# A change to a kernel

A Trainium2 kernel in Tile. Each change is traced through the code before it is run; then its result is given, and at the end why.

## The inputs

The reference program's inputs, by name, type and shape:

~~~text
L0_attn_x: float32 [8, 512, 512]
L0_attn_w_attn: float32 [512, 1536]
L0_attn_b_attn: float32 [1536]
L0_attn_w_proj: float32 [512, 512]
L0_attn_b_proj: float32 [512]
L0_ffn_w_fc: float32 [2048, 512]
L0_ffn_w_proj: float32 [512, 2048]
~~~

## The kernel

This version passes the check below. Parts that the changes do not touch are left out, as marked.

~~~python
from contextlib import ExitStack
import concourse.bass as bass
import concourse.tile as tile
from concourse import mybir
from concourse.bass import ts
from concourse.masks import make_causal_mask, make_identity
from concourse._compat import with_exitstack
F32 = mybir.dt.float32
F32R = mybir.dt.float32r
F16 = mybir.dt.float16
BF16 = mybir.dt.bfloat16
I32 = mybir.dt.int32
AF = mybir.ActivationFunctionType
# ... lines 14 to 20 stand in the diff
THETA = 10000.0
EPS_LN = 1e-5
# ... lines 23 to 32 stand in the diff
    tc: tile.TileContext,
    x: bass.AP,
    w_attn: bass.AP,
    b_cols: bass.AP,
    w_proj: bass.AP,
    b_proj: bass.AP,
    w_fcT: bass.AP,
    w_outT: bass.AP,
    rope: bass.AP,
    rope_cols: bass.AP,
    out: bass.AP,
):
    nc = tc.nc
    B, T, E = x.shape
    FF = w_fcT.shape[1]
    NT = T // P
    NE = E // P
    NF = FF // P
# ... lines 51 to 62 stand in the diff
    small = ctx.enter_context(tc.tile_pool(name="small", bufs=3))
    ps_sc = ctx.enter_context(tc.tile_pool(name="ps_sc", bufs=2, space=PSUM))
    ps_mm = ctx.enter_context(tc.tile_pool(name="ps_mm", bufs=4, space=PSUM))
    def row_tile():
        return rowp.tile([P, 512], F32, tag="row", name="row")
    def mm_tile():
        return ps_mm.tile([P, 512], F32, tag="mm", name="mm")
    def sc_tile():
        return ps_sc.tile([P, 2, 512], F32, tag="sc", name="sc")
    def tiny(n=1, name="tiny"):
        return small.tile([P, n], F32, tag=f"{name}{n}", name=name)
    def f(ap):
        return ap.bitcast(F32)
    ident = const.tile([P, P], F32)
    make_identity(nc, ident)
    ident_r = const.tile([P, P], F32R)
    nc.vector.tensor_copy(ident_r, ident)
    ident_b = const.tile([P, P], BF16)
    make_identity(nc, ident_b)
    mask_b = const.tile([P, P], BF16)
    make_causal_mask(nc, mask_b, mask_val=MASKED)
    ones = const.tile([P, P], F32)
    nc.gpsimd.memset(ones, 1.0)
    mhalf = const.tile([P, 1], F32)
# ... lines 87 to 94 stand in the diff
        mv = tiny(2, "mv")
        for j, r in enumerate(rows):
# ... lines 97 to 110 stand in the diff
    cs = x1p.tile([P, 2, E // 2], F32, tag="x1", name="cs")
    def qk_biases():
        n = 2 * NE
        t = tiny(n, "bt")
        nc.vector.tensor_tensor(bqk, bcol[:, 0:n], rcol[:, 0:n], ALU.mult)
        nc.vector.tensor_tensor(t, bcol[:, n : 2 * n], rcol[:, n : 2 * n], ALU.mult)
        nc.vector.tensor_tensor(bqk, bqk, t, ALU.add)
    def rotate(dst, w, c, s, eng):
        wv = w.rearrange("p s (f two) -> p s f two", two=2)
        dv = dst.rearrange("p s (f two) -> p s f two", two=2)
        a, bb = wv[:, :, :, 0], wv[:, :, :, 1]
        shape = [P, w.shape[1], w.shape[2] // 2]
        c, s = (t[:, None, :].to_broadcast(shape) for t in (c, s))
        for n, (x1, x2, op) in enumerate(((c, s, ALU.subtract), (s, c, ALU.add))):
            t = pp.tile([P, 2, *shape[1:]], F32, tag="p", name="rope")
# ... lines 126 to 145 stand in the diff
        rot = x1p.tile([P, NE, P], F32, tag="x1", name="rot")
# ... lines 147 to 177 stand in the diff
                vi[:, k : k + 1], ex[0:1, ts(k, P)], ones[0:1, 0:1], start=True, stop=True
            )
        nc.vector.tensor_copy(vinv, vi[:, :NE])
# ... lines 181 to 202 stand in the diff
        nc.sync.dma_start(out=bp_bc, in_=b_proj.partition_broadcast(P))
        add = mm_tile()
        for k in range(NE):
            bv = pp.tile([P, P], F32, tag="p", name="bv")
            nc.vector.tensor_scalar(
                bv, ones, bcol[:, 4 * NE + k : 4 * NE + k + 1], None, ALU.mult
            )
            nc.tensor.matmul(add, bv, raw[:, k, :], start=(k == 0), stop=(k == NE - 1))
# ... lines 211 to 218 stand in the diff
    def pieces(n):
        src = (w_fcT, w_outT)[n].rearrange("(c p) f -> p c f", p=P)
        dst = (wfc, wout)[n]
        for i in range(NF):
            c, f0 = divmod(i * 512, src.shape[2])
            t = tp.tile([P, 512], F32, tag=f"qT8{i % 2}", name="tw")
            nc.sync.dma_start(out=t, in_=src[:, c, f0 : f0 + 512])
            yield i, t, dst[:, c, f0 : f0 + 512]
    tsums = [const.tile([P, NF], F32, tag=f"tsum{n}", name="tsum") for n in range(2)]
    def magnitudes(n):
        for i, t, _ in pieces(n):
            nc.scalar.activation(t, t, AF.Abs, accum_out=tsums[n][:, i : i + 1])
            yield
    def thresholds(n):
        rows = const.tile([P, 1], F32, tag=f"tps{n}", name="tps")
        nc.vector.tensor_reduce(rows, tsums[n], AX.X, ALU.add)
        tot = mm_tile()
        nc.tensor.matmul(tot[:, 0:1], ones, rows, start=True, stop=True)
        inv_n = 1.0 / (E * FF)
        half = const.tile([P, 1], F32, tag=f"thalf{n}", name="thalf")
        nhalf = const.tile([P, 1], F32, tag=f"tnhalf{n}", name="tnhalf")
        gq = const.tile([P, 1], F32, tag=f"tgq{n}", name="tgq")
        nc.vector.tensor_scalar(half, tot[:, 0:1], inv_n, EPS_BIT, ALU.mult, ALU.add)
        nc.vector.tensor_scalar(half, half, 0.5, None, ALU.mult)
        nc.vector.tensor_scalar(nhalf, half, -1.0, None, ALU.mult)
        nc.vector.tensor_scalar(gq, tot[:, 0:1], inv_n, 1.0 / Q_S, ALU.mult, ALU.mult)
        gqs[n], thr[n] = gq, (half, nhalf)
    def ternarize(n):
        for i, t, d in pieces(n):
            half, nhalf = thr[n]
            neg = tp.tile([P, 512], BF16, tag=f"q{i % 2}", name="neg")
            nc.vector.tensor_scalar(neg, t, nhalf, None, ALU.is_lt)
            nc.vector.scalar_tensor_tensor(d, t, half, neg, ALU.is_gt, ALU.subtract)
# ... lines 252 to 291 stand in the diff
                n = 0
                for hw, hx in PASSES:
# ... lines 294 to 301 stand in the diff
                        n += 1
                        if n == 6:
# ... lines 304 to 324 stand in the diff
                        yield
            bias = bqk[:, s * NG + g : s * NG + g + 1]
            hi, lo = (src[:, 1, :], src[:, 0, :]) if s == 0 else (src[:, 2, :], src[:, 3, :])
            nc.scalar.activation(hi, ps, AF.Identity, bias=bias)
            nc.vector.scalar_tensor_tensor(lo, ps, bias, f(hi), ALU.add, ALU.subtract)
            yield
    def stack(u):
        st, src = stacks[u % NST], srcs.pop(u)
        for j in range(2):
            rows = slice((u % 2 * 2 + j) * HD, (u % 2 * 2 + j + 1) * HD)
            for n, sl in enumerate((slice(1, 3), slice(1, 4, 2), slice(0, 3, 2))):
                nc.sync.dma_start(out=f(st[ts(n, HD), j, :, :]), in_=f(src[rows, sl, :]))
        yield
    def maxima(u):
        st, nmx = stacks[u % NST], nmxs[u % 2]
        nm = small.tile([P, NT, 2], F32, tag="nmax", name="nmax")
        for i in range(NT):
            n = (i + 1) * P
            sc = sc_tile()
            for j in range(2):
                nc.tensor.matmul(
                    sc[:, j, : max(n, 256)],
                    st[0:KR, j, 0, ts(i, P)],
                    st[0:KR, j, 1, : max(n, 256)],
                    start=True,
                    stop=False,
                )
# ... lines 352 to 377 stand in the diff
        def key_block(dst, j, c, q0):
            nc.tensor.matmul(
                dst, st[:, j, 1, ts(c, P)], st[:, j, 0, q0 * P :], start=True, stop=False
            )
        for j in range(2):
            ps = sc_tile()
            for c in range(2):
                key_block(ps[:, c, : T - c * P], j, c, c)
                nc.tensor.matmul(ps[:, c, :P], mask_b, ident_b, start=False, stop=True)
            flat = ps.rearrange("p c q -> p (c q)")
            halves.append(exps(flat[:, : 7 * P], [7 * P]))
            yield
        ps = sc_tile()
        for j in range(2):
            key_block(ps[:, j, : 2 * P], j, 3, 2)
            nc.tensor.matmul(ps[:, j, P : 2 * P], mask_b, ident_b, start=False, stop=True)
            key_block(ps[:, j, 2 * P :], j, 2, 2)
            nc.tensor.matmul(ps[:, j, 2 * P : 3 * P], mask_b, ident_b, start=False, stop=True)
        halves.append(exps(ps[:, :, P:], [2, 3 * P]))
        yield
    def weighted(u):
        b, p = divmod(u, NPAIR)
        halves = probs.pop(u)
        if p % 2 == 0:
            ons[b, p // 2] = act1.tile([P, NT, P], F32, tag="on", name="on")
        on = ons[b, p // 2]
        vt = vts[p // 4 * NT : (p // 4 + 1) * NT]
        for j in range(2):
            h = (2 * p + j) % 8
            o = ps_mm.tile([P, NT, 2 * HD + 1], F32, tag="mm", name="o")
            for i in range(NT):
                blocks = []
                for c in range(i + 1):
                    for half in range(2):
                        if c < 2:
                            t = halves[j][half]
                            at = i * P if c == 0 else (3 + i) * P
                        else:
                            t = halves[2][half][:, j, :]
                            at = 0 if c == 3 else (i - 1) * P
                        blocks.append((t[:, at : at + P], vt[c][:, h, :]))
                for n, (pt, v) in enumerate(blocks):
                    nc.tensor.matmul(
                        o[:, i, :], pt, v, start=(n == 0), stop=(n == len(blocks) - 1)
                    )
            rs = tiny(NT, "rs")
            nc.vector.reciprocal(rs, o[:, :, 2 * HD])
            os_ = small.tile([P, NT, HD], F32, tag="os", name="os", bufs=2)
            nc.vector.tensor_reduce(
                os_,
                o[:, :, : 2 * HD].rearrange("p i (a d) -> p i d a", a=2),
                AX.X,
                ALU.add,
            )
# ... lines 432 to 438 stand in the diff
            )
# ... lines 440 to 450 stand in the diff
        nc.gpsimd.tensor_scalar(nm, mv[:, 0:1], -1.0, None, ALU.mult)
        if scale is None:
            inv_sqrt(r, mv[:, 1:2], EPS_LN)
        else:
            nc.gpsimd.tensor_scalar(r, mv[:, 1:2], scale, scale, ALU.mult, ALU.mult)
            inv_sqrt(r, r, EPS_LN)
            nc.gpsimd.tensor_scalar(r, r, scale, None, ALU.mult)
        return nm, r
# ... lines 459 to 470 stand in the diff
                n += 1
# ... lines 472 to 478 stand in the diff
        nc.sync.dma_start(out=x1, in_=x[b, ts(i, P), :])
        nc.gpsimd.tensor_tensor(x1, x1, y, ALU.add)
        x1s[b, i] = x1
        yield
    def scale_of(top):
        s = tiny(name="qs")
        nc.vector.reciprocal(s, top)
        nc.vector.tensor_scalar(s, s, Q_S, None, ALU.mult)
        return s
    def quantised_T(rows, s, q=None, qT=None):
        n = rows.shape[1] // P
        if q is None:
            q = [tp.tile([P, n * P], F16, tag=f"q{h}", name="q") for h in range(2)]
        if qT is None:
            qT = [
                tp.tile([P, n, P], F16, tag=f"qT{n}{h}", name="qT", bufs=1 if n == NE else 2)
                for h in range(2)
            ]
        nc.vector.tensor_scalar(rows, rows, s, Q_S, ALU.mult, ALU.min)
        nc.scalar.copy(q[0], rows)
        nc.vector.scalar_tensor_tensor(q[1], rows, -Q_S, q[0], ALU.max, ALU.subtract)
        for h in range(2):
            nc.sync.dma_start_transpose(out=qT[h], in_=q[h])
        return qT
    ff = {}
    def ff_front(b, c, spare=False):
        x1 = x1s[b, c]
        mv = stats(x1)
        nm = tiny(name="nm")
        nc.vector.tensor_scalar(nm, mv[:, 0:1], -1.0, None, ALU.mult)
        xs = row_tile()
        nc.gpsimd.tensor_scalar(xs, x1, nm, 1.0, ALU.add, ALU.mult)
        top = tiny(name="top")
        nc.vector.tensor_reduce(top, xs, AX.X, ALU.max, apply_absolute_value=True)
        r1, v2, sc = tiny(name="r1"), tiny(name="v2"), tiny(name="fsc")
        inv_sqrt(r1, mv[:, 1:2], EPS_LN)
        nc.gpsimd.tensor_scalar(v2, mv[:, 1:2], r1, r1, ALU.mult, ALU.mult)
        inv_sqrt(v2, v2, EPS_BIT)
        nc.gpsimd.tensor_scalar(sc, top, r1, v2, ALU.mult, ALU.mult)
        nc.gpsimd.tensor_scalar(sc, sc, gqs[0], None, ALU.mult)
        qT = None
        if spare:
            t = act1.tile([P, 2, NE, P], F16, tag="on", name="qT")
            qT = [t[:, half] for half in range(2)]
        ff[b, c] = [quantised_T(xs, scale_of(top), qT=qT), sc]
        yield
    def ff_expand(b, c, spare=False):
# ... lines 526 to 536 stand in the diff
        pss = []
        for o2 in range(2):
            ps = sc_tile()
            pss.append(ps)
            for o1 in range(2):
                o = 2 * o2 + o1
                for n in range(2 * NE):
                    nc.tensor.matmul(
                        ps[:, o1, :],
                        xsT[n // NE][:, n % NE, :],
                        wfc[:, n % NE, ts(o, 512)],
                        start=(n == 0),
                        stop=(n == 2 * NE - 1),
                    )
            nc.scalar.activation(
                h[:, ts(o2, 1024)],
                ps.rearrange("p a f -> p (a f)"),
                AF.Gelu,
                scale=sc,
                accum_out=hsum[:, o2 : o2 + 1],
            )
            yield
        nm = tiny(name="hnm")
        nc.vector.tensor_scalar(nm, hsum[:, 0:1], hsum[:, 1:2], -1.0 / FF, ALU.add, ALU.mult)
        hsq, htop = tiny(2, "hsq"), tiny(2, "htop")
        for o2 in range(2):
            hh = h[:, ts(o2, 1024)]
            nc.gpsimd.tensor_scalar(hh, hh, nm, 1.0, ALU.add, ALU.mult)
            nc.vector.tensor_reduce(
                htop[:, o2 : o2 + 1], hh, AX.X, ALU.max, apply_absolute_value=True
            )
        for o2 in range(2):
            junk = tp.tile([P, 1024], BF16, tag="q0", name="junk")
            nc.scalar.activation(
                junk, h[:, ts(o2, 1024)], AF.Square, accum_out=hsq[:, o2 : o2 + 1]
            )
        top = tiny(name="htop")
        nc.vector.tensor_reduce(top, htop, AX.X, ALU.max)
        s = scale_of(top)
        r, sc = tiny(name="hr"), tiny(name="hsc")
        nc.gpsimd.tensor_scalar(r, hsq[:, 0:1], hsq[:, 1:2], 1.0 / FF, ALU.add, ALU.mult)
        inv_sqrt(r, r, EPS_BIT)
        nc.gpsimd.tensor_scalar(sc, top, r, gqs[1], ALU.mult, ALU.mult)
        yield
        hTs = []
        for o2 in range(2):
            hTs.append(quantised_T(h[:, ts(o2, 1024)], s, q[o2], qT[o2]))
            yield
        ff[b, c] = [hTs, sc]
    def ff_contract(b, c):
        hTs, sc = ff.pop((b, c))
        ps = mm_tile()
        n = 0
        for o2, hT in enumerate(hTs):
            for half in range(2):
                for k in range(NF // 2):
                    nc.tensor.matmul(
                        ps,
                        hT[half][:, k, :],
                        wout[:, o2 * NF // 2 + k, :],
                        start=(n == 0),
                        stop=(n == 2 * NF - 1),
                    )
                    n += 1
                    if n % 4 == 0:
                        yield
        nm, r = norm_coeffs(stats(ps), sc)
        y = row_tile()
        nc.vector.tensor_scalar(y, ps, nm, r, ALU.add, ALU.mult)
        nc.gpsimd.tensor_tensor(y, y, x1s.pop((b, c)), ALU.add)
        nc.sync.dma_start(out=out[b, ts(c, P), :], in_=y)
        yield
    def step(gen):
        return next(gen, None)
    def run(*gens):
        for gen in gens:
            for _ in gen:
                pass
    def weave(main, fill):
        n = 0
        for k, m in enumerate(main):
            step(m)
            while n * len(main) < (k + 1) * len(fill):
                step(fill[n])
                n += 1
    xTs, srcs, probs, ons, oTs, x1s = {}, {}, {}, {}, {}, {}
    NU = B * NPAIR
    idle = iter(())
    def body():
        nc.sync.dma_start(
            out=cs.rearrange("p a f -> p (a f)"),
            in_=rope.rearrange("a f -> (a f)").partition_broadcast(P),
# ... lines 629 to 639 stand in the diff
        QK = queries_keys(0, 0)
        run_some(QK, 4)
        make_qk_weights(1, 1)
        run(QK, stack(0), stack(1), queries_keys(0, 1))
        M, S = idle, maxima(0)
        run_some(S, NT)
        make_v_weights()
        run(values(0, 0))
        T = [ternarize(0), ternarize(1)]
        for u in range(NU):
            b, p = divmod(u, NPAIR)
            M, S = S, maxima(u + 1) if u + 1 < NU else idle
            A = probabilities(u)
            W = weighted(u - 1) if u else idle
            G = gather(*divmod((u - 3) // 2, NG)) if p % 2 and u > 2 else idle
            if u + 2 < NU:
                run(stack(u + 2))
            fill = []
            if p in (1, 3):
                fill += [queries_keys(b, (p + 3) // 2)] * 8
            if p == 4:
                fill += [values(b, 1)] * 8
            if b + 1 < B:
                if p in (5, 7):
                    fill += [queries_keys(b + 1, (p - 5) // 2)] * 8
                if p == 3:
                    X1 = prepare_x(b + 1)
                if p == 4:
                    fill += [X1] * 4
                if p == 6:
                    fill += [values(b + 1, 0)] * 8
            P0 = idle
            if b:
                if p == 1:
                    P0 = project(b - 1, 0)
                if p == 2:
                    for i in range(1, NT):
                        fill += [project(b - 1, i)] * 2
            fb, n = divmod(u - NPAIR - 2, NPAIR)
            X = ff_expand(fb, n // 2) if fb >= 0 and n % 2 == 0 else idle
            C = ff_contract(fb, n // 2) if fb >= 0 and n % 2 else idle
            run_some(M, 1)
            if p:
                run_some(X, 2)
            if fb >= 0 and n % 2 and n < NPAIR - 1:
                run(ff_front(fb, n // 2 + 1))
            if p == 0:
                weave([X, S, X, S, S, A, W, S, A, W, A], fill)
            else:
                weave([S, S, G, S, S, P0, P0, A, W, A, W, A], fill)
            run(P0)
            if p == 1 and b:
                run(ff_front(b - 1, 0))
            if p == 3 and b + 1 < B:
                run_some(X1, 2)
            weave([C] * 8, [])
            run(X, C)
            run(*fill)
            if u < 2:
                run(magnitudes(u))
            if u in (0, 2):
                make_qk_weights(0, u // 2 + 2)
                make_qk_weights(1, u // 2 + 2)
            if u == 3:
                make_proj_weights()
                thresholds(0)
                thresholds(1)
            if 4 <= u < 8:
                run_some(T[(u - 4) // 2], 8)
        tail()
    def run_some(gen, n):
        for _ in range(n):
            step(gen)
    def tail():
        b = B - 1
        X = ff_expand(b - 1, 3)
        W = weighted(NU - 1)
        run(ff_front(b - 1, 3)) if (b - 1, 3) not in ff else None
        weave([X, W, X, W], [])
        run(X)
        run(gather(b, NG - 1), project(b, 0), ff_front(b, 0), project(b, 1), ff_front(b, 1, True))
        run(ff_contract(b - 1, 3), project(b, 2), project(b, 3))
        Xs = [ff_expand(b, c, c % 2 == 1) for c in range(NT)]
# ... lines 723 to 735 left out
):
# ... lines 737 to 739 left out
    freqs = np.float32(THETA) ** -(np.arange(0, HD, 2, dtype=np.float32) / np.float32(HD))
# ... lines 741 to 744 left out
    rope_cols = np.concatenate(
        [np.tile(t.reshape(-1, P).T, (1, 2)) for t in per_column], axis=1
    )
    cols = np.asarray(L0_attn_b_attn).reshape(-1, P).T
    n_qk = cols.shape[1] // 3 * 2
    swapped = cols[:, :n_qk].reshape(P // 2, 2, n_qk)[:, ::-1].reshape(P, n_qk)
    b_cols = np.concatenate([cols[:, :n_qk], swapped, cols[:, n_qk:]], axis=1)
    given = {
# ... lines 753 to 757 left out
        "w_fcT": np.asarray(L0_ffn_w_fc).T,
        "w_outT": np.asarray(L0_ffn_w_proj).T,
# ... lines 760 to 764 left out
    for name, a in given.items():
        a = np.ascontiguousarray(a)
        arrays[f"in_{name}"] = a
        args.append(
            nc.dram_tensor(
                f"in_{name}", a.shape, mybir.dt.from_np(a.dtype), kind="ExternalInput"
            ).ap()
        )
    args.append(nc.dram_tensor("out", given["x"].shape, F32, kind="ExternalOutput").ap())
# ... lines 774 to 777 left out
~~~

## The check

Each version is built for the chip and then run in the instruction-level simulator with its race detector on. The run must end, and the outputs must be finite and agree with the reference within bounds. A version can fail by a data race, a semaphore race, a deadlock, NaN or inf, wrong values, a read of memory that it has not written, or a refusal by the build. The simulator fills memory that was never written with NaN and refuses most reads of bytes that still belong to an earlier tile. Tile gives a tile its slot at its first write; tiles of one tag take their slots in the order in which the code first writes them, while other ready work may be reordered; a deadlock over slots is found when the kernel is built. The race detector takes semaphore waits and drains, with what follows from them, as order. Queue order serves between TensorE's matmuls and transposes, except in the row-tile case below; on another engine it does not order a compute instruction's write after an earlier compute instruction's read, whatever the distance. It also counts as data races, when nothing orders them, two engines on one PSUM bank and 32-partition quadrant, reads included; two matmuls from different row tiles of one tiling mode into one bank and quadrant; and two Pool instructions in which different Q7 cores both read or both write the same 16 partitions, the cores being counted from each operand's start partition. A wait on an engine's compute instruction covers its earlier compute instructions. Most reads of SBUF or PSUM bytes last written under another tensor's name are refused, padding included.

## Change 1, to the kernel above

~~~diff
--- before.py
+++ after.py
@@ -14,7 +14,6 @@
 ALU = mybir.AluOpType
 AX = mybir.AxisListType
 PSUM = bass.MemoryType.PSUM
-DRAM = bass.MemoryType.DRAM
 P = 128
 N_HEAD = 16
 HD = 32
@@ -23,10 +22,12 @@
 EPS_BIT = 1e-6
 Q_B = 128.0
 Q_S = 32768.0
-MASKED = -float(2.0**100)
+MASKED = -float(2.0**126)
+X_S = 2.0**10
+V_S = 2.0**5
 EXP_SHIFT = 5.5
 KR = 3 * HD
-KM = KR + 8
+KM = KR + 16
 @with_exitstack
 def block_kernel(
     ctx: ExitStack,
@@ -51,12 +52,10 @@
     NG = N_HEAD // 4
     NPAIR = N_HEAD // 2
     const = ctx.enter_context(tc.tile_pool(name="const", bufs=1))
-    dram = ctx.enter_context(tc.tile_pool(name="dram", bufs=1, space=DRAM))
-    wp_ = ctx.enter_context(tc.tile_pool(name="wp_", bufs=3))
     x1p = ctx.enter_context(tc.tile_pool(name="x1p", bufs=4))
     act1 = ctx.enter_context(tc.tile_pool(name="act1", bufs=1))
     srcp = ctx.enter_context(tc.tile_pool(name="srcp", bufs=1))
-    hp_ = ctx.enter_context(tc.tile_pool(name="hp", bufs=1))
+    hp_ = ctx.enter_context(tc.tile_pool(name="hp", bufs=2))
     pp = ctx.enter_context(tc.tile_pool(name="pp", bufs=2))
     rowp = ctx.enter_context(tc.tile_pool(name="rowp", bufs=4))
     tp = ctx.enter_context(tc.tile_pool(name="tp", bufs=2))
@@ -87,8 +86,8 @@
     nc.gpsimd.memset(mhalf, -0.5)
     shift = const.tile([P, 1], F32)
     nc.gpsimd.memset(shift, EXP_SHIFT)
-    def inv_sqrt(dst, var, eps):
-        nc.gpsimd.tensor_scalar(dst, var, eps, None, ALU.add)
+    def inv_sqrt(dst, var, eps, times=1.0):
+        nc.gpsimd.tensor_scalar(dst, var, eps, times**-2, ALU.add, ALU.mult)
         nc.gpsimd.tensor_tensor(dst, dst, mhalf, ALU.pow)
     def stats(*rows):
         st = small.tile([P, 4, 6], F32, tag="st", name="st")
@@ -97,14 +96,14 @@
             nc.vector.bn_stats(st[:, j, :], r)
         nc.vector.bn_aggr(mv, st[:, : len(rows), :])
         return mv
-    def split(dst_hi, dst_lo, src):
-        nc.scalar.copy(dst_hi, src)
-        nc.vector.tensor_tensor(dst_lo, src, f(dst_hi), ALU.subtract)
-    def transpose4(rows):
-        tr = mm_tile()
-        for k in range(NE):
-            nc.tensor.transpose(tr[:, ts(k, P)], rows[:, ts(k, P)], ident)
-        return tr
+    def top_of(dst, ps, rows):
+        m = tiny(name="wm")
+        nc.vector.tensor_reduce(m, rows, AX.X, ALU.max, apply_absolute_value=True)
+        nc.tensor.matmul(ps, ones, m, start=True, stop=True)
+        nc.vector.tensor_scalar(dst, ps, 2.0**-34, None, ALU.max)
+        nc.vector.tensor_scalar(
+            dst.bitcast(I32), dst.bitcast(I32), 0x7F800000, None, ALU.bitwise_and
+        )
     bcol = const.tile([P, 5 * NE], F32)
     rcol = const.tile([P, 4 * NE], F32)
     bqk = const.tile([P, 2 * NG], F32)
@@ -126,20 +125,14 @@
             eng.tensor_tensor(t[:, 0], a, x1, ALU.mult)
             eng.tensor_tensor(t[:, 1], bb, x2, ALU.mult)
             eng.tensor_tensor(dv[:, :, :, n], t[:, 0], t[:, 1], op)
-    w_dram, w_made = {}, {}
-    def w_tile():
-        return wp_.tile([P, 1024], F32R, tag="w", name="wt")
-    def keep(key, wt):
-        w_dram[key] = dram.tile([P, 1024], F32, tag=f"wd{key}", name="wd")
-        nc.sync.dma_start(out=w_dram[key], in_=f(wt))
-        w_made[key] = wt
-    def weights(key):
-        if key in w_made:
-            return w_made.pop(key)
-        wt = w_tile()
-        nc.sync.dma_start(out=f(wt), in_=w_dram[key])
-        return wt
     wr = w_attn.rearrange("(c p) f -> p c f", p=P)
+    wqk = {
+        (s, g): const.tile([P, 2, E], F16, tag=f"w{'qk'[s]}{g}", name="wqk")
+        for s in range(2)
+        for g in range(NG)
+    }
+    qk_top = const.tile([P, 2 * NG], F32)
+    e_scale = const.tile([P, NG], F32)
     def make_qk_weights(s, g):
         w = x1p.tile([P, NE, P], F32, tag="x1", name="wraw")
         nc.sync.dma_start(out=w, in_=wr[:, :, s * E + g * P : s * E + (g + 1) * P])
@@ -147,31 +140,46 @@
         at = slice(g * P // 2, (g + 1) * P // 2)
         rotate(rot, w, cs[:, 0, at], cs[:, 1, at], nc.gpsimd if s and g > 1 else nc.vector)
         rot = rot.rearrange("p c f -> p (c f)")
-        wt = w_tile()
-        nc.scalar.copy(wt[:, 0:512], rot)
-        nc.vector.tensor_tensor(wt[:, 512:1024], rot, f(wt[:, 0:512]), ALU.subtract)
-        keep(f"{'qk'[s]}{g}", wt)
-    def qk_weights(s, g):
-        return weights(f"{'qk'[s]}{g}").rearrange("p (h k f) -> p h k f", h=2, k=NE)
+        n = s * NG + g
+        top, sc = tiny(name="wtop"), tiny(name="wsc")
+        top_of(top, mm_tile()[:, 0:1], rot)
+        nc.vector.reciprocal(sc, top)
+        nc.vector.tensor_scalar(sc, sc, 2.0**14, None, ALU.mult)
+        nc.vector.tensor_scalar(qk_top[:, n : n + 1], top, 2.0**-14 / X_S, None, ALU.mult)
+        nc.vector.tensor_scalar(
+            bqk[:, n : n + 1], bqk[:, n : n + 1], sc, X_S, ALU.mult, ALU.mult
+        )
+        if s:
+            nc.vector.tensor_tensor(
+                e_scale[:, g : g + 1], qk_top[:, g : g + 1], qk_top[:, n : n + 1], ALU.mult
+            )
+        hi, lo = (wqk[s, g][:, h, :] for h in range(2))
+        nc.scalar.activation(hi, rot, AF.Copy, scale=sc)
+        nc.vector.scalar_tensor_tensor(lo, rot, sc, hi, ALU.mult, ALU.subtract)
     vinv = const.tile([P, NE], F32)
+    wv = [const.tile([P, NE, E], F16, tag=f"wv{h}", name="wv") for h in range(2)]
     def make_v_weights():
         raw = hp_.tile([P, NE, E], F32, tag="h", name="wvraw")
         nc.sync.dma_start(out=raw, in_=wr[:, :, 2 * E : 3 * E])
         tot = mm_tile()
         for k in range(NE):
-            wabs = pp.tile([P, E], F32, tag="p", name="wabs")
-            nc.scalar.activation(wabs, raw[:, k, :], AF.Abs)
-            nc.tensor.matmul(tot, ones, wabs, start=(k == 0), stop=(k == NE - 1))
-        bnd = x1p.tile([P, E], F32, tag="x1", name="bnd")
+            sq = pp.tile([P, E], F32, tag="p", name="sq")
+            nc.scalar.activation(sq, raw[:, k, :], AF.Square)
+            nc.tensor.matmul(tot, ones, sq, start=(k == 0), stop=(k == NE - 1))
+        vs = x1p.tile([P, E], F32, tag="x1", name="vs")
         ex = x1p.tile([P, E], F32, tag="x1", name="ex")
-        nc.vector.tensor_scalar(bnd, tot, float(E) ** 0.5 * 1.001, 2.0**-90, ALU.mult, ALU.max)
+        nc.vector.tensor_scalar(vs, tot, float(E) * 1.01, 2.0**-100, ALU.mult, ALU.max)
         nc.vector.tensor_scalar(
-            ex.bitcast(I32), bnd.bitcast(I32), 0x7F800000, None, ALU.bitwise_and
+            ex.bitcast(I32),
+            vs.bitcast(I32),
+            0x7F000000,
+            1,
+            ALU.bitwise_and,
+            ALU.logical_shift_right,
         )
-        vs = bnd
         nc.vector.reciprocal(vs, ex)
-        nc.vector.tensor_scalar(vs, vs, 2.0**14, None, ALU.mult)
-        nc.vector.tensor_scalar(ex, ex, 2.0**-14, None, ALU.mult)
+        nc.vector.tensor_scalar(vs, vs, 2.0 ** (14 - 65) * V_S, None, ALU.mult)
+        nc.vector.tensor_scalar(ex, ex, 2.0 ** (65 - 14), None, ALU.mult)
         vi = mm_tile()
         for k in range(NE):
             nc.tensor.matmul(
@@ -181,22 +189,12 @@
         for half in range(2):
             at = slice(half * 256, (half + 1) * 256)
             w = raw[:, :, at]
-            nc.vector.tensor_tensor(
-                w, w, vs[:, None, at].to_broadcast([P, NE, 256]), ALU.mult
-            )
-            wts = [w_tile() for _ in range(2)]
-            hi, lo = (wt.rearrange("p (k f) -> p k f", k=NE) for wt in wts)
-            nc.scalar.copy(hi, w)
-            nc.vector.tensor_tensor(lo, w, f(hi), ALU.subtract)
-            for h in range(2):
-                keep(f"v{half}{h}", wts[h])
-                if half:
-                    w_made.pop(f"v{half}{h}")
-    def v_weights(half):
-        return [weights(f"v{half}{h}").rearrange("p (k f) -> p k f", k=NE) for h in range(2)]
+            nc.vector.tensor_tensor(w, w, vs[:, None, at].to_broadcast([P, NE, 256]), ALU.mult)
+            nc.scalar.copy(wv[0][:, :, at], w)
+            nc.vector.tensor_tensor(wv[1][:, :, at], w, wv[0][:, :, at], ALU.subtract)
     bp_bc = const.tile([P, E], F32)
-    wph = const.tile([P, NE, E], F32R)
-    wpl = const.tile([P, NE, E], F32R)
+    wp = [const.tile([P, NE, E], F16, tag=f"wp{h}", name="wp") for h in range(2)]
+    p_scale = const.tile([P, 1], F32)
     def make_proj_weights():
         raw = hp_.tile([P, NE, E], F32, tag="h", name="wpraw")
         nc.sync.dma_start(out=raw, in_=w_proj.rearrange("(c p) f -> p c f", p=P))
@@ -211,8 +209,13 @@
         nc.vector.scalar_tensor_tensor(bp_bc, add, float(E) ** -0.5, bp_bc, ALU.mult, ALU.add)
         for k in range(NE):
             nc.vector.tensor_scalar(raw[:, k, :], raw[:, k, :], vinv[:, k : k + 1], None, ALU.mult)
-        nc.scalar.copy(wph, raw)
-        nc.vector.tensor_tensor(wpl, raw, f(wph), ALU.subtract)
+        top, sc = tiny(name="wtop"), tiny(name="wsc")
+        top_of(top, mm_tile()[:, 0:1], raw.rearrange("p k f -> p (k f)"))
+        nc.vector.reciprocal(sc, top)
+        nc.vector.tensor_scalar(sc, sc, 2.0**14, None, ALU.mult)
+        nc.vector.tensor_scalar(p_scale, top, float(E) ** -0.5 * 2.0**-14, None, ALU.mult)
+        nc.scalar.activation(wp[0], raw, AF.Copy, scale=sc)
+        nc.vector.scalar_tensor_tensor(wp[1], raw, sc, wp[0], ALU.mult, ALU.subtract)
     wfc = const.tile([P, NE, FF], BF16)
     wout = const.tile([P, NF, E], BF16)
     gqs, thr = {}, {}
@@ -252,40 +255,49 @@
             yield
     NST = 3
     stacks = [const.tile([KM, 2, 2, T], F32R, tag=f"st{n}", name="st") for n in range(NST)]
-    nmxs = [const.tile([P, KR + 64], F32R, tag=f"nmx{n}", name="nmx") for n in range(2)]
+    nmxs = [const.tile([P, KR + 4 * 17], F32R, tag=f"nmx{n}", name="nmx") for n in range(2)]
     vts = [
         const.tile([P, N_HEAD // 2, 2 * HD + 1], F16, tag=f"vt{n}", name="vt") for n in range(2 * NT)
     ]
     def fill_constants():
-        for st in stacks:
-            for j in range(2):
-                nc.gpsimd.memset(f(st[KR:KM, j, 1, :]), 1.0)
+        for j in range(2):
+            own = tiny(name="own")
+            cols = ident[:, KR:KM].rearrange("p (h j i) -> p h j i", h=2, j=2)[:, :, j, :]
+            nc.vector.tensor_reduce(own, cols, AX.XY, ALU.add)
+            for st in stacks:
+                nc.gpsimd.tensor_scalar(
+                    st[KR:KM, j, 1, :],
+                    ones[KR:KM, 0:1].to_broadcast([KM - KR, T]),
+                    own[KR:KM, :],
+                    None,
+                    ALU.mult,
+                )
         for t in nmxs:
             nc.gpsimd.memset(f(t), 0.0)
         for t in vts:
             nc.gpsimd.memset(t[:, :, 2 * HD : 2 * HD + 1], 1.0)
     def prepare_x(b):
-        xT = xTs[b] = [act1.tile([P, NE, T], F32R, tag=f"xT{h}", name="xT") for h in range(2)]
-        xns = []
-        for c in range(NT + 2):
-            if c >= 2:
-                tr = transpose4(xns[c - 2]).rearrange("p (k t) -> p k t", t=P)
-                at = ts(c - 2, P)
-                split(xT[0][:, :, at], xT[1][:, :, at], tr)
-            if c < NT:
-                xn = row_tile()
-                nc.sync.dma_start(out=xn, in_=x[b, ts(c, P), :])
-                mv = stats(xn)
-                r, nm = tiny(name="r"), tiny(name="nm")
-                inv_sqrt(r, mv[:, 1:2], EPS_LN)
-                nc.gpsimd.tensor_scalar(nm, mv[:, 0:1], -1.0, None, ALU.mult)
-                nc.gpsimd.tensor_scalar(xn, xn, nm, r, ALU.add, ALU.mult)
-                xns.append(xn)
-            yield
+        xT = xTs[b] = [act1.tile([P, NT, NE, P], F16, tag=f"xT{h}", name="xT") for h in range(2)]
+        for c in range(NT):
+            xn = row_tile()
+            nc.sync.dma_start(out=xn, in_=x[b, ts(c, P), :])
+            mv = stats(xn)
+            r, nm = tiny(name="r"), tiny(name="nm")
+            inv_sqrt(r, mv[:, 1:2], EPS_LN, X_S)
+            nc.gpsimd.tensor_scalar(nm, mv[:, 0:1], -1.0, None, ALU.mult)
+            nc.gpsimd.tensor_scalar(xn, xn, nm, r, ALU.add, ALU.mult)
+            yield
+            halves_T(xn, [t[:, c] for t in xT])
+            yield
+    def halves_T(rows, dst):
+        q = [tp.tile([P, rows.shape[1]], F16, tag=f"hT{h}", name="hT") for h in range(2)]
+        nc.scalar.copy(q[0], rows)
+        nc.gpsimd.tensor_tensor(q[1], rows, q[0], ALU.subtract)
+        for h in range(2):
+            nc.sync.dma_start_transpose(out=dst[h], in_=q[h])
     PASSES = ((0, 0), (1, 0), (0, 1))
     def values(b, half):
             xT = xTs[b]
-            w = v_weights(half)
             for c in range(NT):
                 vt = vts[half * NT + c]
                 ps = mm_tile()
@@ -294,8 +306,8 @@
                     for k in range(NE):
                         nc.tensor.matmul(
                             ps[:, :256],
-                            xT[hx][:, k, ts(c, P)],
-                            w[hw][:, k, :],
+                            xT[hx][:, c, k, :],
+                            wv[hw][:, k, half * 256 : (half + 1) * 256],
                             start=(n == 0),
                             stop=(n == 3 * NE - 1),
                         )
@@ -304,21 +316,28 @@
                             yield
                 v = ps[:, :256].rearrange("p (h d) -> p h d", d=HD)
                 hi = vt[:, :, 0:HD]
-                nc.scalar.copy(hi, v)
-                nc.vector.tensor_tensor(vt[:, :, HD : 2 * HD], v, hi, ALU.subtract)
+                back = 1.0 / (X_S * V_S)
+                nc.scalar.activation(hi, v, AF.Copy, scale=back)
+                nc.vector.scalar_tensor_tensor(
+                    vt[:, :, HD : 2 * HD], v, back, hi, ALU.mult, ALU.subtract
+                )
                 yield
     def queries_keys(b, g):
         xT = xTs[b]
         src = srcp.tile([P, 4, T], F32R, tag="src", name="src")
         srcs[b * NPAIR + 2 * g] = srcs[b * NPAIR + 2 * g + 1] = src
         for s in range(2):
-            w = qk_weights(s, g)
+            w = wqk[s, g].rearrange("p h (k f) -> p h k f", f=P)
             ps = mm_tile()
             n = 0
             for hw, hx in PASSES:
                 for k in range(NE):
                     nc.tensor.matmul(
-                        ps, w[:, hw, k, :], xT[hx][:, k, :], start=(n == 0), stop=(n == 3 * NE - 1)
+                        ps,
+                        w[:, hw, k, :],
+                        xT[hx][:, :, k, :],
+                        start=(n == 0),
+                        stop=(n == 3 * NE - 1),
                     )
                     n += 1
                     if n % 3 == 0 and n < 3 * NE:
@@ -352,26 +371,26 @@
                 nc.tensor.matmul(sc[:, j, ts(i, P)], ident_b, mask_b, start=False, stop=True)
             nc.vector.tensor_reduce(nm[:, i, :], sc[:, :, :n], AX.X, ALU.max, negate=True)
             yield
-        d = nmx[:, KR:].rearrange("p (j s) -> p j s", s=32)
-        hi, lo = d[:, :, 0:28:9], d[:, :, 4:32:9]
-        nmT = nm.rearrange("p i j -> p j i")
-        nc.vector.tensor_copy(hi, nmT)
-        nc.vector.tensor_tensor(lo, nmT, f(hi), ALU.subtract)
-        for j in range(2):
-            tr = ps_mm.tile([P, T], F32R, tag="mm", name="mT")
-            for i in range(NT):
-                at = (j * NT + i) * 8
-                nc.tensor.transpose(tr[:KM, ts(i, P)], nmx[:, at : at + KM], ident_r)
-            nc.scalar.copy(st[KR:KM, j, 0, :], f(tr[KR:KM, :]))
+        d = nmx[:, KR:].rearrange("p (i s) -> p i s", s=17)
+        hi, lo = d[:, :, 0:8:4], d[:, :, 8:16:4]
+        nc.vector.tensor_copy(hi, nm)
+        nc.vector.tensor_tensor(lo, nm, f(hi), ALU.subtract)
+        tr = ps_mm.tile([P, T], F32R, tag="mm", name="mT")
+        for i in range(NT):
+            nc.tensor.transpose(tr[:KM, ts(i, P)], nmx[:, i * 16 : i * 16 + KM], ident_r)
+        rows = f(tr[KR:KM, None, :]).to_broadcast([KM - KR, 2, T])
+        nc.scalar.copy(st[KR:KM, :, 0, :], rows)
         yield
     def probabilities(u):
         st = stacks[u % NST]
         halves = probs[u] = []
+        g = u % NPAIR // 2
+        scale = e_scale[:, g : g + 1]
         def exps(ps, shape):
             p = pp.tile([P, *shape], F32, tag="p", name="p")
             hi = pp.tile([P, *shape], F16, tag="ph", name="ph", bufs=4)
             lo = pp.tile([P, *shape], F16, tag="pl", name="pl", bufs=4)
-            nc.scalar.activation(p, ps, AF.Exp, bias=shift)
+            nc.scalar.activation(p, ps, AF.Exp, bias=shift, scale=scale)
             nc.scalar.copy(hi, p)
             (nc.gpsimd if len(shape) == 1 else nc.vector).tensor_tensor(lo, p, hi, ALU.subtract)
             return hi, lo
@@ -432,7 +451,7 @@
             nc.vector.scalar_tensor_tensor(
                 on[:, :, ts(h % 4, HD)],
                 os_,
-                float(E) ** -0.5,
+                1.0,
                 rs[:, :, None].to_broadcast([P, NT, HD]),
                 ALU.mult,
                 ALU.mult,
@@ -440,11 +459,8 @@
             yield
     def gather(b, g):
         on = ons.pop((b, g))
-        tr = mm_tile()
-        for i in range(NT):
-            nc.tensor.transpose(tr[:, ts(i, P)], on[:, i, :], ident)
-        oT = oTs[b, g] = [act1.tile([P, T], F32R, tag=f"oT{g}{h}", name="oT") for h in range(2)]
-        split(oT[0], oT[1], tr)
+        oT = oTs[b, g] = [act1.tile([P, NT, P], F16, tag=f"oT{g}{h}", name="oT") for h in range(2)]
+        halves_T(on.rearrange("p i f -> p (i f)"), oT)
         yield
     def norm_coeffs(mv, scale=None):
         nm, r = tiny(name="nm"), tiny(name="r")
@@ -459,12 +475,12 @@
     def project(b, i):
         ps = mm_tile()
         n = 0
-        for w, half in ((wph, 0), (wpl, 0), (wph, 1)):
+        for hw, ho in PASSES:
             for k in range(NE):
                 nc.tensor.matmul(
                     ps,
-                    oTs[b, k][half][:, ts(i, P)],
-                    w[:, k, :],
+                    oTs[b, k][ho][:, i, :],
+                    wp[hw][:, k, :],
                     start=(n == 0),
                     stop=(n == 3 * NE - 1),
                 )
@@ -472,7 +488,7 @@
                 if n == 6:
                     yield
         y = row_tile()
-        nc.vector.tensor_tensor(y, ps, bp_bc, ALU.add)
+        nc.vector.scalar_tensor_tensor(y, ps, p_scale, bp_bc, ALU.mult, ALU.add)
         nm, r = norm_coeffs(stats(y))
         nc.gpsimd.tensor_scalar(y, y, nm, r, ALU.add, ALU.mult)
         x1 = x1p.tile([P, E], F32, tag="x1", name="x1")
@@ -526,11 +542,13 @@
         xsT, sc = ff.pop((b, c))
         q = qT = [None, None]
         if spare:
-            h = act1.tile([P, FF], F32, tag="xT0", name="h")
+            h = hp_.tile([P, FF], F32, tag="h", name="h")
             t = srcp.tile([P, 2, 2, FF // 2], F16, tag="src", name="q")
             q = [[t[:, o2, half] for half in range(2)] for o2 in range(2)]
-            t = act1.tile([P, 2, 2, NF // 2, P], F16, tag="xT1", name="qT")
-            qT = [[t[:, o2, half] for half in range(2)] for o2 in range(2)]
+            qT = []
+            for o2 in range(2):
+                t = act1.tile([P, 2, NF // 2, P], F16, tag=f"xT{o2}", name="qT")
+                qT.append([t[:, half] for half in range(2)])
         else:
             h = hp_.tile([P, FF], F32, tag="h", name="h")
         hsum = tiny(2, "hsum")
@@ -629,11 +647,11 @@
         )
         X1 = prepare_x(0)
         run_some(X1, 2)
-        make_qk_weights(0, 0)
-        make_qk_weights(1, 0)
         nc.sync.dma_start(out=bcol, in_=b_cols)
         nc.sync.dma_start(out=rcol, in_=rope_cols)
         qk_biases()
+        make_qk_weights(0, 0)
+        make_qk_weights(1, 0)
         run(X1)
         fill_constants()
         make_qk_weights(0, 1)
~~~

### Trace

1. Hunks in order.
 - MASKED becomes -2^126. X_S and V_S are new, and KM goes from 104 to 112.
 - The dram and `wp_` pools go, and `hp` gets 2 buffers.
 - `inv_sqrt` gains `times`. `top_of` replaces `split` and `transpose4`.
 - q/k weights become resident F16 `wqk`, with `qk_top`, `e_scale` and a scaled `bqk`.
 - v weights become F16 `wv` with new scaling, and projection weights become F16 `wp` with `p_scale`.
 - `nmxs` has 164 columns, and `fill_constants` writes row selectors.
 - `prepare_x` and `gather` use `halves_T` (tag `hT0/1`, DMA transposes).
 - `values`, `queries_keys`, `maxima`, `exps` and `project` are adapted.
 - Spare `ff_expand` takes `h` from `hp_` and `qT` from tags `xT0`, `xT1`.
 - `qk_biases` moves ahead of the first weights.

2. Space, bytes per partition, with E=T=512, FF=2048.
 - const: 2112 (idents, mask, ones, columns), 256 (bcol, rcol, bqk, qk_top, e_scale), wqk 16384, vinv 32, wv 8192, bp_bc 2048, wp 8192, p_scale 32, wfc+wout 32768, thresholds 384, stacks 24576, nmxs 1344, vts 8448. Sum 104768.
 - x1p 8192, act1 18432, src 8192, hp 16384, pp 21504, row 8192, tp 22528 (with hT 4096). Running total 208192.
 - `small` is about 3.4 KiB, giving roughly 211.6 thousand against about 212,800.
 It fits by a little over 1 KiB. The removed and added large buffers both come to 36864. PSUM is unchanged: 2x2 banks plus 4.

3. Row selectors. `d` has stride 17, with hi at s=0,4 and lo at s=8,12. Block i transposes `nmx[:, i*16 : i*16 + KM]`, so row KR+r holds column KR+16i+r. The entry at 17i+4j+8h lands at r=i+4j+8h. For i=0 rows are 0,4,8,12; for i=3 they are 3,7,11,15. Neighbour i+1 starts at 17i+17, past 16i+15; neighbour i-1 ends at 17i-5, below 16i. The last read ends at column 160 of 164, and the memset covers every column. `own` sums identity columns over (h, i) at fixed j, giving exactly those rows a one. Selectors and maxima agree.

4. Legality there. `tensor_scalar` on Pool reads `ones[KR:KM, 0:1]` and `own[KR:KM, :]`, all SBUF, and writes F32R. Cores counted from start partition 96 differ from a full-width instruction's, so a full-width Pool instruction that reads or writes partitions 96 to 111 of any tensor, such as the memsets of `nmxs`, matters if nothing orders the two. The other uses of `ones` are `bv` on VectorE and matmuls; `own` is written by VectorE. The six instructions share start 96, hence one core. The memset of `ones` is a producer Tile waits for. The broadcast copy `rows` is read from PSUM by ScalarE, which may do that.

5. Scales of q and k. `top` is a power of two below the sum of maxima, and that sum is below 2·top, so |rot·sc| < 2^15, inside F16. |x| ≤ sqrt(512), times 2^10, is about 23170. `bqk` receives sc·X_S, the scale of the PSUM sum. `e_scale` = top_q·top_k·2^-28/2^20 undoes both. With top ≥ 2^-34, e_scale ≥ 2^-116, so the mask still becomes at most -2^10 before exp and gives 0. `nm` is in scaled units and joins before the scale. Does any `bqk` column get scaled before it is written? `qk_biases()` now stands ahead of `make_qk_weights(0, 0)`. Each (s,g) is made once, s=0 before s=1, so `qk_top` is written before `e_scale` reads it. Groups 2 and 3 are made at u=0 and u=2, used at p=1 and p=3.

6. v scaling. `0x7F000000` then a shift by 1 gives ex = 2^((e>>1)-127). With bound b = sqrt(512·sum w²), b·vs reaches about 2^18.5, and w is at most b/22.6, so F16 holds up to about 2^14. `back` removes X_S·V_S, leaving v below about 2^13.5. `vinv` = ex·2^51 is the inverse of the remaining scale. `p_scale` carries E^-0.5 and top·2^-14, cancelling `sc`. The old E^-0.5 in `weighted` becomes 1.0. `bv` is multiplied into `raw` before `vinv` is applied, as its formula needs. All consistent.

7. Transposes. `halves_T` writes `dst[p, k, t]` from `q[t, k*128+p]`, the shape `quantised_T` already uses. `xT[hx][:, c, k, :]` and `oTs[b, k][ho][:, i, :]` match. `xT[hx][:, :, k, :]` streams 4x128 columns in token order into 512 PSUM columns. The Trainium skill does not say how the builder compares a 2-D output with a 3-D moving operand; the element counts agree. F16 is 2 bytes, and offsets of 1024 are 32-byte aligned. All transposes go through sync, so there is one stream.

8. Slot of `xT`, one buffer. Question: at p=3 `run_some(X1, 2)` now reaches `halves_T` for c=0, the first write of the next batch's xT, while `values(b, 1)` reads the old one at p=4. Formerly the first two steps stopped short of xT. Is there a cycle? The transpose needs the old tile's release, so it needs `values(b, 1)`. That needs only old xT, `wv`, `vts` and `mm` slots. The `mm` user ahead of it at p=4 is maxima's `mT`; weighted's `o`, which reads `vts` of the first half, comes after it. At b=0 no ff work exists yet. For a later batch, the ff_contract at p=3 uses transposes issued earlier. `hT` has two buffers, and `values` takes none; gather of u=3 comes before. No dependency runs from the blocked transpose to `values`, so reordering of ready work lets it finish. This holds as far as the scheduler passes over the blocked write.

9. Spare tiles. `qT` is 2·8·128·2 = 4096 bytes, equal to xT. c=3 needs c=1's contraction done, as it did with the single tile in xT1. `h` alternates over two `hp` slots where it alternated between hp and xT0. The tail ordering is in lines left out.

10. Remaining: `prepare_x` yields 8 times; the start uses `run(X1)`, and p=4 ends with `run(*fill)`, so batch b+1 is complete before p=5. `inv_sqrt` gives times/sqrt(var+eps).

11. Forecast: no fault is established. The riskiest access is the early first write to `xT` at p=3. Step 8 closes it because `values(b, 1)` depends on nothing behind that write; a slot deadlock at build is the main residual. A pass is expected.

Verdict before the run: it passes the check (chance of passing: 70 in 100).

### Result

The version passed the check.

## Why change 1 passed

A near version read memory that it had not written, or went out of bounds:

~~~text
RuntimeError: Attempt to read data for sbuf tensor bqk_113 (id: 15) accessed memory that's uninitialized
~~~

From that version to this one:

~~~diff
--- before.py
+++ after.py
@@ -170,11 +170,15 @@
         ex = x1p.tile([P, E], F32, tag="x1", name="ex")
         nc.vector.tensor_scalar(vs, tot, float(E) * 1.01, 2.0**-100, ALU.mult, ALU.max)
-        nc.gpsimd.tensor_tensor(vs, vs, mhalf.to_broadcast([P, E]), ALU.pow)
         nc.vector.tensor_scalar(
-            vs.bitcast(I32), vs.bitcast(I32), 0x7F800000, None, ALU.bitwise_and
+            ex.bitcast(I32),
+            vs.bitcast(I32),
+            0x7F000000,
+            1,
+            ALU.bitwise_and,
+            ALU.logical_shift_right,
         )
-        nc.vector.reciprocal(ex, vs)
-        nc.vector.tensor_scalar(vs, vs, 2.0**14 * V_S, None, ALU.mult)
-        nc.vector.tensor_scalar(ex, ex, 2.0**-14, None, ALU.mult)
+        nc.vector.reciprocal(vs, ex)
+        nc.vector.tensor_scalar(vs, vs, 2.0 ** (14 - 65) * V_S, None, ALU.mult)
+        nc.vector.tensor_scalar(ex, ex, 2.0 ** (65 - 14), None, ALU.mult)
         vi = mm_tile()
         for k in range(NE):
@@ -644,9 +648,9 @@
         X1 = prepare_x(0)
         run_some(X1, 2)
-        make_qk_weights(0, 0)
-        make_qk_weights(1, 0)
         nc.sync.dma_start(out=bcol, in_=b_cols)
         nc.sync.dma_start(out=rcol, in_=rope_cols)
         qk_biases()
+        make_qk_weights(0, 0)
+        make_qk_weights(1, 0)
         run(X1)
         fill_constants()
~~~

`make_qk_weights` now scales the bias in place: `bqk[:, n : n + 1], bqk[:, n : n + 1], sc, X_S, ALU.mult, ALU.mult`. It therefore reads a column that only `qk_biases()` first writes. In the kernel before the change that function never touched `bqk`, so it could run before `qk_biases()`. In `body()` the change places `qk_biases()`, with the `bcol` and `rcol` loads, ahead of `make_qk_weights(0, 0)`. All eight columns are then written before any is scaled, and each (s, g) pair is scaled once.

The near version kept both `make_qk_weights` calls above `qk_biases()`. Its first multiply on `bqk` read column 0 of a `const` tile with no earlier writer, and the message names exactly that tile, `bqk_113`, as uninitialized. Tile tracks dependencies in the order in which the code gives the instructions, so it could not draw an edge from a later write. Even with readable bytes, `qk_biases()` would then have overwritten group 0's scaled columns with unscaled ones (not run). The deciding rule, that a read of unwritten memory is refused, comes from the check and the message.

The other hunk, the new v scale, shares no bytes with `bqk`; the message says nothing about it.

On a chip. No chip run of this version is shown, and a pass in the simulator leaves that open.

The trace in hindsight. Step 5 decided it: it asked "Does any `bqk` column get scaled before it is written?" and closed that with the moved `qk_biases()`, the line whose place below the two calls stopped the near version.

Recounted: 104768 bytes of const, 208192 before `small`, about 3424 for `small`, total 211616 of about 212,800; `e_scale` at least 2^-116; selector rows i+4j+8h; last read at column 160 of 164.

The result settles step 2's fit, step 7's 2-D output against a 3-D moving operand, and step 8's early `xT` write, which rested on a guess that the scheduler passes over a blocked write. Step 9 left the tail's order to left-out lines; the pass covers it.

To carry over. When a change makes a setup function update a constant tile in place, find the tile's first writer and check that every call of that function stands after it in the build order, and that no later full write discards the update.
